# Decoder layer with a grouped state-space mixer and quantised feature stage

A Trainium2 kernel in raw Bass, and a series of changes to it. Each change is traced through the code, then its result is given.

The kernel runs eight groups of eight steps, with the first and last group unrolled and the six between in a `Fori` loop on each engine. SP loads weights and decay rows; ACT and Pool split the weights into high and low parts; PE projects them into alternating `ps_in` banks, with a few early tiles in `ps_o`, and multiplies decays by turned inputs into `ps_y`. DVE and ACT apply the convolution, gating and scaling, and PE accumulates the output projection in `ps_o`. A step projects its own tiles while it also handles tiles one, two and three steps old, through `lagged`. Counting semaphores order everything across engines and guard every reuse of the rings `e`, `hid`, `z`, `z_hi` and `wo_lo`.

## The inputs

The reference program's inputs, by name, type and shape:

~~~text
x: float32 [2, 256, 512]
ctx_4096: float32 [2, 512, 512]
L0_attn_norm_w: float32 [512]
L0_attn_in_proj_w: float32 [18560, 512]
L0_attn_conv_w: float32 [10240, 4]
L0_attn_conv_b: float32 [10240]
L0_attn_dt_bias: float32 [128]
L0_attn_A_log: float32 [128]
L0_attn_Dp: float32 [128]
L0_attn_gnorm_w: float32 [8192]
L0_attn_out_proj_w: float32 [512, 8192]
L0_xattn_x1_scale: float32 [1]
L0_xattn_x1_zp: float32 [1]
L0_xattn_x2_scale: float32 [1]
L0_xattn_x2_zp: float32 [1]
L0_ffn_up: float32 [16, 32, 128]
L0_ffn_down: float32 [16, 128, 32]
L0_ffn_perm: int32 [512]
~~~

## The kernel

This version passes the check below. Parts that the changes do not touch are left out, as marked.

~~~python
from contextlib import ExitStack
import concourse.bass as bass
from concourse import mybir
F32 = mybir.dt.float32
F32R = mybir.dt.float32r
BF16 = mybir.dt.bfloat16
I32 = mybir.dt.int32
ALU = mybir.AluOpType
ACT = mybir.ActivationFunctionType
P = 128
BATCH, SEQ, D = 2, 256, 512
TOK = BATCH * SEQ
TT = TOK // P
DK = D // P
GROUPS, HEADS, HD = 8, 128, 64
GH = HEADS // GROUPS
INNER = HEADS * HD
GC = INNER // GROUPS
CT = GC // P
STEPS = GROUPS * CT
TAPS = 4
PAR = TAPS + 1
NIN = 2 + 2 * CT
NCONV = 2 + CT
LEAD = 2
EPS = 1e-5
W_RING, RAW_RING = 6, 6
WO_RING, RAWO_RING = 4, 2
E_RING = 4
MASKED = -1e30
CTX = 512
FH, FD, FM = 16, 32, 128
MAGIC = 1.5 * 2.0 ** 23
B_STEP, C_STEP = 3, 5
def wait(eng, sem, value):
    if isinstance(value, int) and value <= 0:
        return
    eng.wait_ge(sem, value)
def is_first(n):
    return isinstance(n, int) and n == 0
def is_last(n):
    return isinstance(n, int) and n == GROUPS - 1
def step_tiles(n, t):
    extra = {B_STEP: ["B"], C_STEP: ["C"]}.get(t, [])
    return [("h", t), ("g", t)] + ([] if is_last(n) else [(x, t) for x in extra])
def body_tiles(n):
    return [tile for t in range(CT) for tile in step_tiles(n, t)]
def tile_index(n, tile):
    return LEAD + NIN * n + body_tiles(n).index(tile)
def conv_index(n, tile):
    return LEAD + NCONV * n + [x for x in body_tiles(n) if x[0] != "g"].index(tile)
def param_slot(tile):
    return {"B": 0, "C": 1}.get(tile[0], 2 + tile[1])
def lagged(n, t, lag):
    return (n, t - lag) if t >= lag else (n - 1, t - lag + CT)
def before_start(n, t):
    return isinstance(n, int) and n < 0
def decoder_layer(nc, x, ctx_in, w_in, w_dt, w_out, conv_first, conv_par, norm_w, dt_bias, a_log, d_skip,
                  gnorm, quant, up, down, perm, perm_by_part, out):
    acs_dram = nc.dram_tensor("acs_rows", [HEADS, 3, BATCH, P], F32, kind="Internal").ap()
    with ExitStack() as ctx:
        def sb(name, shape, dt=F32):
            return ctx.enter_context(nc.sbuf_tensor(name, shape, dt))
        def psum(name, shape):
            return ctx.enter_context(nc.psum_tensor(name, shape, F32))
        def sem(name):
            return ctx.enter_context(nc.semaphore(name))
# ... lines 68 to 160 left out
        s_zhi = sem("z_hi_done")
        s_zlo = sem("z_lo_done")
        s_sq = sem("square_done")
        s_sqs = sem("square_sum_done")
# ... lines 165 to 253 left out
        def out_bank(t):
            return ps_o[:, t, :]
        def feature_bank(k):
            return (ps_in[:, 0, :], ps_in[:, 1, :], ps_y[:, :], ps_t[:, :])[k]
        def wide_bank(i):
            return ps_o[:, i % 4, :]
        def w_slot(n, tile):
            return (LEAD + body_tiles(n).index(tile)) % W_RING
        def raw_count(n, tile):
            return (NIN // RAW_RING * 16) * n + 16 * ((LEAD + body_tiles(n).index(tile)) // RAW_RING + 1)
        def early(n, tile):
            return is_first(n) and tile_index(n, tile) < 8
        def in_bank(n, tile):
            i = LEAD + body_tiles(n).index(tile)
            if early(n, tile):
                return (ps_in[:, 0, :], ps_in[:, 1, :], ps_o[:, 0, :], ps_o[:, 1, :])[i % 4]
            return ps_in[:, i % 2, :]
        def conv_dst(tile):
            return {"B": bc[:, 0, :], "C": bc[:, 1, :]}.get(tile[0], hid[:, tile[1] % 4, :])
        def conv_order(n, tile):
            return LEAD + [a for a in body_tiles(n) if a[0] != "g"].index(tile)
        block = ctx.enter_context(nc.Block())
        @block.sync
        def _(sp):
# ... lines 278 to 287 left out
            def load_in(n, tile):
                j = tile_index(n, tile)
                wait(sp, s_lo, j - RAW_RING + 1)
                sp.dma_start(raw[:, w_slot(n, tile), :], w_in[bass.ds(j, 1), :, :].rearrange("a p c -> (a p) c"))\
                  .then_inc(s_raw[w_slot(n, tile)], 16)
            def load_out(m, q):
                wait(sp, s_olo, CT * m + q - RAWO_RING + 1)
                sp.dma_start(rawo[:, q % RAWO_RING, :], w_out[bass.ds(CT * m + q, 1), :, :]
                             .rearrange("a p c -> (a p) c")).then_inc(s_rawo[q % RAWO_RING], 16)
            def load_rows(m, q):
                u = CT * m + q
                wait(sp, s_y, u - E_RING + 1)
                row = acs_dram[bass.ds(2 * u, 2), :, :, :].rearrange("h k b i -> (h k b i)")
                sp.dma_start(e[:, q % E_RING, :, :, :, :].rearrange("p h k b i -> p (h k b i)"),
                             row.partition_broadcast(P)).then_inc(s_rows[q % E_RING], 16)
            def load_context(c):
                wait(sp, s_q2, c - 1)
                sp.dma_start(craw[:, c % 2, :], ctx_in[c // DK, (c % DK) * P:(c % DK + 1) * P, :])\
                  .then_inc(s_ctx[c % 2], 16)
            def step(n, t):
                if not (is_first(n) and t < 2) and not (is_last(n) and t == CT - 1):
                    load_rows(*((n, t + 1) if t + 1 < CT else (n + 1, 0)))
                ahead = (n, t + 2) if t + 2 < CT else (n + 1, t + 2 - CT)
                if not (is_last(n) and t + 2 >= CT):
                    for tile in step_tiles(*ahead):
                        load_in(ahead[0], tile)
                if is_first(n):
# ... lines 315 to 329 left out
                    if t < 3:
                        return
                load_out(*lagged(n, t, 1))
            for tile in step_tiles(0, 0) + step_tiles(0, 1):
                load_in(0, tile)
# ... lines 335 to 352 left out
        def _(pool):
            pool.memset(half[:, :, :], -0.5).then_inc(s_pp, 1)
            pool.memset(ident[:, :], 0.0).then_inc(s_pp, 1)
            pool.memset(sel[:, :], 1.0).then_inc(s_pp, 1)
            pool.wait_ge(s_pp, 3)
            pool.affine_select(out=ident[:, :], in_=ident[:, :], compare_op=ALU.not_equal, fill=1.0, base=0,
                               pattern=[[-1, P]], channel_multiplier=1).then_inc(s_pp, 1)
            pool.affine_select(out=sel[:, :], in_=sel[:, :], compare_op=ALU.is_ge, fill=0.0, base=0,
                               pattern=[[1, P]], channel_multiplier=-HD).then_inc(s_pp, 1)
            pool.wait_ge(s_pp, 5)
            pool.affine_select(out=sel[:, :], in_=sel[:, :], compare_op=ALU.is_ge, fill=0.0, base=HD - 1,
                               pattern=[[-1, P]], channel_multiplier=HD).then_inc(s_pp, 1)
            pool.iota(iota_row[:, :], [[1, D]], base=0, channel_multiplier=0,
                      allow_small_or_imprecise_dtypes=True).then_inc(s_iota, 1)
            pool.iota(dcol[:, :], [[P, DK]], base=0, channel_multiplier=1,
                      allow_small_or_imprecise_dtypes=True).then_inc(s_iota, 1)
            pool.wait_ge(s_var, 2)
            pool.tensor_tensor(rstds[:, :, :], rstds[:, :, :], half[:, :, :], ALU.pow).then_inc(s_rst, 1)
            pool.wait_ge(s_pa, 2)
            pool.tensor_tensor(wo_lo[:, dt_slot, :], wdt_raw, wo_hi[:, dt_slot, :].bitcast(F32),
                               ALU.subtract).then_inc(s_dtw, 1)
            def split(j, slot):
                pool.wait_ge(s_hi, j + 1)
                wait(pool, s_in, j - W_RING + 1)
                pool.tensor_tensor(w_lo[:, slot, :], raw[:, slot, :], w_hi[:, slot, :].bitcast(F32),
                                   ALU.subtract).then_inc(s_lo, 1)
            def split_in(n, tile):
                split(tile_index(n, tile), w_slot(n, tile))
            def split_out(m, q):
                u = CT * m + q
                pool.wait_ge(s_ohi, u + 1)
                wait(pool, s_ou, u - WO_RING + 1)
                pool.tensor_tensor(wo_lo[:, q % WO_RING, :], rawo[:, q % RAWO_RING, :],
                                   wo_hi[:, q % WO_RING, :].bitcast(F32), ALU.subtract).then_inc(s_olo, 1)
            def rows_arrived(m, q):
                pool.wait_ge(s_rows[q % E_RING], 16 * (CT // E_RING * m + q // E_RING + 1))
            def mask_rows(m, q):
                for k in (0, 2):
                    d = e[:, q % E_RING, :, k, :, :]
                    last = pool.affine_select(out=d, in_=d, compare_op=ALU.is_ge, fill=MASKED, base=0,
                                              pattern=[[0, 2], [0, BATCH], [1, P]], channel_multiplier=-1)
                last.then_inc(s_msk, 1)
            def decays_off(m, q):
                u = CT * m + q
                pool.wait_ge(s_exp, 2 * u + 1)
                if q == 0:
                    pool.wait_ge(s_gm, 2 * m + 2)
                o = e[:, q % E_RING, :, 1, :, :].rearrange("p h b i -> p h (b i)")
                pool.tensor_tensor(o, o, gm[:, 1, :, :].rearrange("p b i -> p (b i)").unsqueeze(1)
                                   .broadcast_to([P, 2, BATCH * P]), ALU.mult).then_inc(s_mb, 1)
            def add_square(m, q):
                pool.wait_ge(s_sq, CT * m + q + 1)
                if q > 1:
                    pool.wait_ge(s_sqs, (CT - 1) * m + q - 1)
                pool.tensor_tensor(sqsum[:, :], sqsum[:, :], sq[:, :], ALU.add).then_inc(s_sqs, 1)
            def group_rms(m):
                pool.wait_ge(s_ms, m + 1)
                pool.tensor_tensor(rgrp[:, :], ssum[:, :], half[:, 0, :], ALU.pow).then_inc(s_r, 1)
            def context(c):
                pool.wait_ge(s_ctx[c % 2], 16 * (c // 2 + 1))
                if c == 0:
                    pool.wait_ge(s_qd, 1)
                a = craw[:, c % 2, :]
                pool.tensor_scalar(a, a, qd[:, 1:2], qs[:, 3:4], ALU.mult, ALU.add).then_inc(s_cs, 1)
                pool.wait_ge(s_cs, c + 1)
                pool.tensor_scalar(a, a, 0.0, 255.0, ALU.max, ALU.min).then_inc(s_cc, 1)
                pool.wait_ge(s_cc, c + 1)
                pool.tensor_scalar(q2[:, c, :], a, MAGIC, -(MAGIC + 128.0), ALU.add, ALU.add).then_inc(s_q2, 1)
            def start_residual(k):
                pool.wait_ge(s_u, k + 1)
                pool.tensor_tensor(res[:, k, :], res[:, k, :], u_in[:, k, :], ALU.add).then_inc(s_res, 1)
            def step(n, t):
                if t == 2 and not is_first(n):
                    group_rms(n - 1)
                ahead = (n, t + 1) if t + 1 < CT else (n + 1, 0)
                tiles = [] if is_last(n) and t + 1 == CT else step_tiles(*ahead)
                lead = is_first(n) and t < 3
                if tiles:
                    split_in(ahead[0], tiles[0])
                m, q = lagged(n, t, 2)
                if q and not lead:
                    add_square(m, q)
                if tiles:
                    split_in(ahead[0], tiles[1])
                if is_first(n) and t == 2:
                    rows_arrived(0, 0)
                    mask_rows(0, 0)
                    rows_arrived(0, 1)
                    mask_rows(0, 1)
                    decays_off(0, 0)
                if not (is_first(n) and t < 2):
                    decays_off(*lagged(n, t, 1))
                    rows_arrived(n, t)
                    split_out(m, q)
                    mask_rows(n, t)
                if len(tiles) > 2:
                    split_in(ahead[0], tiles[2])
                if is_first(n):
                    if t == 0:
                        for k in range(TT):
                            start_residual(k)
                    context(t)
            for j in range(2):
                split(j, j)
            for tile in step_tiles(0, 0):
                split_in(0, tile)
            for t in range(CT):
                step(0, t)
            with pool.Fori(1, GROUPS - 1) as n:
                for t in range(CT):
                    step(n, t)
            for t in range(CT):
                step(GROUPS - 1, t)
            last_m = GROUPS - 1
            add_square(last_m, CT - 2)
            split_out(last_m, CT - 2)
            decays_off(last_m, CT - 1)
            split_out(last_m, CT - 1)
            add_square(last_m, CT - 1)
            pool.wait_ge(s_iota, 2)
            pool.wait_ge(s_pk, 2)
            pool.wait_ge(s_in, LEAD + NIN * GROUPS - 2)
            for k in range(DK):
                pool.tensor_scalar(take[:, k, :], perm_row[:, :], dcol[:, k:k + 1], None, ALU.is_equal)\
                    .then_inc(s_tp, 1)
                pool.tensor_scalar(put[:, k, :], iota_row[:, :], perm_col[:, k:k + 1], None, ALU.is_equal)\
                    .then_inc(s_tp, 1)
            group_rms(last_m)
            for k, tiles in enumerate((slice(0, 2), slice(2, 4), slice(0, 2), slice(2, 4))):
                pool.wait_ge(s_ev, k + 1)
                pool.tensor_tensor(rstd[:, tiles], rstd[:, tiles], half[:, 0, tiles], ALU.pow).then_inc(s_ep, 1)
# ... lines 484 to 490 left out
        def _(act):
            def cast(j, slot, loaded):
                act.wait_ge(s_raw[slot], loaded)
                wait(act, s_in, j - W_RING + 1)
                act.activation(w_hi[:, slot, :], raw[:, slot, :], ACT.Copy).then_inc(s_hi, 1)
            def cast_in(n, tile):
                cast(tile_index(n, tile), w_slot(n, tile), raw_count(n, tile))
            def cast_out(m, q):
                act.wait_ge(s_rawo[q % RAWO_RING], (CT // RAWO_RING * 16) * m + 16 * (q // RAWO_RING + 1))
                wait(act, s_ou, CT * m + q - WO_RING + 1)
                act.activation(wo_hi[:, q % WO_RING, :], rawo[:, q % RAWO_RING, :], ACT.Copy).then_inc(s_ohi, 1)
            def tap0(n, tile):
                act.wait_ge(s_in, tile_index(n, tile) + 1)
                if tile == ("h", 0):
                    act.wait_ge(s_curc, n + 2)
                if tile[0] == "h":
                    wait(act, s_z1, CT * n + tile[1] - 3)
                else:
                    act.wait_ge(s_sc, 2 * n + 2)
                at = param_slot(tile) * PAR
                act.activation(conv_dst(tile), in_bank(n, tile), ACT.Identity, scale=curc[:, at + 3:at + 4],
                               bias=curc[:, at + 4:at + 5]).then_inc(s_tap0, 1)
            def tanh_of(c, order, dst):
                act.wait_ge(s_taps, c + 1)
                wait(act, s_conv, c - 1)
                act.activation(th[:, order % 2, :], dst, ACT.Tanh, scale=0.5).then_inc(s_cth, 1)
            def conv_tanh(n, tile):
                tanh_of(conv_index(n, tile), conv_order(n, tile), conv_dst(tile))
            def gate_tanh(m, q):
                act.wait_ge(s_in, tile_index(m, ("g", q)) + 1)
                wait(act, s_gate, CT * m + q)
                act.activation(gth[:, :], in_bank(m, ("g", q)), ACT.Tanh, scale=0.5).then_inc(s_gth, 1)
            def exps(m, q):
                u = CT * m + q
                act.wait_ge(s_msk, u + 1)
                if q == 0:
                    act.wait_ge(s_curg, 2 * m + 2)
                for late in (0, 1):
                    for hh in range(2):
                        for b in range(BATCH):
                            h = 2 * q + hh
                            a = e[:, q % E_RING, hh, 2, b, :] if late else e[:, q % E_RING, hh, 0:2, b, :]
                            last = act.activation(a, a, ACT.Exp, bias=nag[:, 2 * b + late, h:h + 1])
                    last.then_inc(s_exp, 1)
            def z_high_and_square(m, q):
                u = CT * m + q
                act.wait_ge(s_z, u + 1)
                wait(act, s_ou, u - 3)
                act.activation(z_hi[:, q % 4, :], z[:, q % 2, :], ACT.Copy,
                               scale=curs[:, CT + q:CT + q + 1]).then_inc(s_zhi, 1)
                if q == 0:
                    wait(act, s_ss, m)
                else:
                    wait(act, s_sqs, (CT - 1) * m + q - 1)
                act.activation(sqsum[:, :] if q == 0 else sq[:, :], z[:, q % 2, :], ACT.Square).then_inc(s_sq, 1)
            def dt_exp():
                act.wait_ge(s_dtv, 1)
                act.activation(sp_e, sp_a, ACT.Exp, scale=-1.0).then_inc(s_dta, 1)
            def dt_log():
                act.wait_ge(s_dtv, 2)
                act.activation(sp_l, sp_w, ACT.Ln).then_inc(s_dta, 1)
                act.preload_act_table(ACT.Exp)
                act.wait_ge(s_dta, 2)
                act.activation(sp_r, sp_l, ACT.Exp, scale=-1.0).then_inc(s_dta, 1)
            def step(n, t):
                ahead = (n, t + 1) if t + 1 < CT else (n + 1, 0)
                tiles = [] if is_last(n) and t + 1 == CT else step_tiles(*ahead)
                extra = {B_STEP + 1: ("B", B_STEP), C_STEP + 1: ("C", C_STEP)}.get(t)
                extra = None if is_last(n) else extra
                lead = is_first(n) and t < 3
                m, q = lagged(n, t, 2)
                if not (is_first(n) and t == 0):
                    gate_tanh(*lagged(n, t, 1))
                if tiles:
                    cast_in(ahead[0], tiles[0])
                if extra:
                    tap0(n, extra)
                if not lead:
                    z_high_and_square(m, q)
                if tiles:
                    cast_in(ahead[0], tiles[1])
                tap0(n, ("h", t))
                if extra:
                    conv_tanh(n, extra)
                if not lead:
                    exps(*lagged(n, t, 1))
                conv_tanh(n, ("h", t))
                if is_first(n) and t == 2:
                    exps(0, 0)
                    exps(0, 1)
                    z_high_and_square(0, 0)
                if not (is_first(n) and t < 2):
                    cast_out(m, q)
                if len(tiles) > 2:
                    cast_in(ahead[0], tiles[2])
            act.wait_ge(s_wdt, 16)
            act.activation(wo_hi[:, dt_slot, :], wdt_raw, ACT.Copy).then_inc(s_pa, 1)
            act.wait_ge(s_par, 16 * 8)
            act.activation(hcol[:, 2:3], hcol[:, 1:2], ACT.Exp).then_inc(s_pa, 1)
            cast(0, 0, 16)
            act.wait_ge(s_nT, TT)
            for k in range(DK):
                act.activation(h_hi[:, k, :], ps_o[:, k, :], ACT.Copy, scale=nw[:, k:k + 1]).then_inc(s_nhi, 1)
            cast(1, 1, 16)
            cast_in(0, ("h", 0))
            dt_exp()
            act.wait_ge(s_in, 1)
            act.activation(bc[:, 0, :], ps_in[:, 0, :], ACT.Identity, scale=conv0[:, 3:4], bias=conv0[:, 4:5])\
               .then_inc(s_tap0, 1)
            cast_in(0, ("g", 0))
            dt_log()
            act.wait_ge(s_in, 2)
            act.activation(bc[:, 1, :], ps_in[:, 1, :], ACT.Identity, scale=conv0[:, PAR + 3:PAR + 4],
                           bias=conv0[:, PAR + 4:PAR + 5]).then_inc(s_tap0, 1)
            for c in range(2):
                tanh_of(c, c, bc[:, c, :])
            for t in range(CT):
                step(0, t)
            with act.Fori(1, GROUPS - 1) as n:
                for t in range(CT):
                    step(n, t)
# ... lines 612 to 614 left out
            gate_tanh(last_m, CT - 1)
            z_high_and_square(last_m, CT - 2)
            exps(last_m, CT - 1)
            cast_out(last_m, CT - 2)
            cast_out(last_m, CT - 1)
            z_high_and_square(last_m, CT - 1)
            act.preload_act_table(ACT.Gelu)
            for t in range(TT):
# ... lines 623 to 650 left out
        def _(dve):
            chain = [0]
            def step_of(ins):
                chain[0] += 1
                ins.then_inc(s_v, 1)
                dve.wait_ge(s_v, chain[0])
# ... lines 657 to 690 left out
            def dt_abs():
                dve.wait_ge(s_dt, 1)
                step_of(dve.tensor_scalar(sp_v, ps_y[:, :], hcol[:, 0:1], None, ALU.add))
                dve.scalar_tensor_tensor(sp_a, sp_v, -1.0, sp_v, ALU.mult, ALU.max).then_inc(s_dtv, 1)
            def dt_w():
                dve.wait_ge(s_dta, 1)
                dve.tensor_scalar(sp_w, sp_e, 1.0, None, ALU.add).then_inc(s_dtv, 1)
                dve.wait_ge(s_dtv, 2)
                step_of(dve.tensor_scalar(sp_a, sp_w, -1.0, None, ALU.add))
                step_of(dve.tensor_tensor(sp_c, sp_e, sp_a, ALU.subtract))
# ... lines 701 to 710 left out
            def dt_keep():
                dve.wait_ge(s_dtt, 1)
                dve.tensor_scalar(naT[:, :, :], ps_t[:, :].rearrange("p (c h) -> p c h", c=TT), -1.0, None,
                                  ALU.mult).then_inc(s_dtT, 1)
                dve.wait_ge(s_dtt, 2)
                dve.tensor_scalar(dtT[:, :, :], ps_y[:, :].rearrange("p (c h) -> p c h", c=TT), 0.5, None,
                                  ALU.mult).then_inc(s_dtT, 1)
                dve.wait_ge(s_dtT, 2)
            def skip_params():
                dve.wait_ge(s_skip, 1)
                step_of(dve.tensor_scalar(skipgn[:, :, 0:CT], ps_t[:, 0:GROUPS * CT]
                                          .rearrange("p (g t) -> p g t", g=GROUPS), 0.5, None, ALU.mult))
# ... lines 723 to 742 left out
            def silu_of(c, order, dst):
                dve.wait_ge(s_cth, c + 1)
                dve.scalar_tensor_tensor(dst, th[:, order % 2, :], 1.0, dst, ALU.add, ALU.mult).then_inc(s_conv, 1)
            def taps(n, tile):
                taps_of(conv_index(n, tile), conv_dst(tile), in_bank(n, tile), curc, param_slot(tile) * PAR)
            def conv_silu(n, tile):
                silu_of(conv_index(n, tile), conv_order(n, tile), conv_dst(tile))
            def gated(m, q):
                dve.wait_ge(s_gth, CT * m + q + 1)
                dve.scalar_tensor_tensor(gate[:, q % 4, :], gth[:, :], 1.0, in_bank(m, ("g", q)), ALU.add, ALU.mult)\
                   .then_inc(s_gate, 1)
            def turned(m, q):
                u = CT * m + q
                dve.wait_ge(s_t, u + 1)
                wait(dve, s_y, u - 1)
                dve.tensor_tensor(
                    hdt[:, q % 2, :, :].rearrange("p c (h d) -> p c h d", h=2),
                    ps_t[:, :].rearrange("p (c h d) -> p c h d", c=TT, h=2),
                    dtg[:, :, 2 * q:2 * q + 2].unsqueeze(3).broadcast_to([P, TT, 2, HD]),
                    ALU.mult).then_inc(s_tf, 1)
            def masked_scores(n):
                wait(dve, s_mb, CT * n)
                dve.wait_ge(s_sc, 2 * n + 1)
                src = ps_t[:, :].rearrange("p (b i) -> p b i", b=BATCH)
                dve.tensor_scalar(gm[:, 0:2, :, :].rearrange("p k b i -> p b k i"),
                                  src.rearrange("p b (k i) -> p b k i", k=2), 0.25, None, ALU.mult).then_inc(s_gm, 1)
                dve.wait_ge(s_sc, 2 * n + 2)
                dve.tensor_scalar(gm[:, 2, :, :].rearrange("p b i -> p (b i)"), ps_y[:, 0:BATCH * P], 0.25, None,
                                  ALU.mult).then_inc(s_gm, 1)
            def decays_diagonal(m, q):
                u = CT * m + q
                dve.wait_ge(s_exp, 2 * u + 2)
                if q == 0:
                    dve.wait_ge(s_gm, 2 * m + 2)
                a = e[:, q % E_RING, :, 0::2, :, :].rearrange("p h k b i -> p h k (b i)")
                g = gm[:, 0::2, :, :].rearrange("p k b i -> p k (b i)").unsqueeze(1)\
                    .broadcast_to([P, 2, 2, BATCH * P])
                dve.tensor_tensor(a, a, g, ALU.mult).then_inc(s_ma, 1)
            def conv_params(n):
                wait(dve, s_tap0, LEAD + NCONV * n)
                dve.tensor_copy(curc[:, :], convp[:, bass.ds(n, 1), :].rearrange("p a c -> p (a c)"))\
                   .then_inc(s_curc, 1)
                dve.wait_ge(s_curc, n + 2)
            def group_params(n):
                wait(dve, s_exp, 2 * CT * n)
                wait(dve, s_tf, CT * n)
                dve.tensor_copy(dtg[:, :, :], dtT[:, :, bass.ds(n * GH, GH)]).then_inc(s_curg, 1)
                dve.tensor_copy(nag[:, :, :], naT[:, :, bass.ds(n * GH, GH)]).then_inc(s_curg, 1)
                dve.wait_ge(s_curg, 2 * n + 2)
            def ssd_params(m):
                wait(dve, s_zhi, CT * m)
                dve.tensor_copy(curs[:, :], skipgn[:, bass.ds(m, 1), :].rearrange("p a c -> p (a c)"))\
                   .then_inc(s_curs, 1)
                dve.wait_ge(s_curs, m + 1)
            def skip_and_gate(m, q):
                u = CT * m + q
                dve.wait_ge(s_y, u + 1)
                wait(dve, s_sq, u - 1)
                dve.scalar_tensor_tensor(z[:, q % 2, :], hid[:, q % 4, :], curs[:, q:q + 1], ps_y[:, :],
                                         ALU.mult, ALU.add).then_inc(s_z1, 1)
                dve.wait_ge(s_z1, u + 1)
                dve.tensor_tensor(z[:, q % 2, :], z[:, q % 2, :], gate[:, q % 4, :], ALU.mult).then_inc(s_z, 1)
            def z_low(m, q):
                u = CT * m + q
                dve.wait_ge(s_zhi, u + 1)
                wait(dve, s_ou, u - 3)
                dve.scalar_tensor_tensor(z_lo[:, q % 4, :], z[:, q % 2, :], curs[:, CT + q:CT + q + 1],
                                         z_hi[:, q % 4, :].bitcast(F32), ALU.mult, ALU.subtract).then_inc(s_zlo, 1)
            def mean_square(m):
                dve.wait_ge(s_ss, m + 1)
                dve.tensor_scalar(ssum[:, :], ps_t[:, 0:TT], 1.0 / (4 * GC), EPS, ALU.mult, ALU.add)\
                   .then_inc(s_ms, 1)
            def add_output(t):
                dve.scalar_tensor_tensor(res[:, t, :], out_bank(t), rgrp[:, t:t + 1], res[:, t, :],
                                         ALU.mult, ALU.add).then_inc(s_of, 1)
            def step(n, t):
                extra = {B_STEP + 1: ("B", B_STEP), C_STEP + 1: ("C", C_STEP)}.get(t)
                extra = None if is_last(n) else extra
                lead = is_first(n) and t < 3
                m, q = lagged(n, t, 2)
                if t == 0:
                    conv_params(n)
                if t == 2:
                    if not is_first(n):
                        mean_square(n - 1)
                    ssd_params(n)
                if not lead:
                    skip_and_gate(m, q)
                if not (is_first(n) and t == 0):
                    gated(*lagged(n, t, 1))
                if extra:
                    taps(n, extra)
                if not lead:
                    z_low(m, q)
                taps(n, ("h", t))
                if extra:
                    conv_silu(n, extra)
                if not lead:
                    turned(*lagged(n, t, 1))
                conv_silu(n, ("h", t))
                if is_first(n) and t == 1:
                    dt_keep()
                    group_params(0)
                if is_first(n) and t == 2:
                    masked_scores(0)
                    turned(0, 0)
                    decays_diagonal(0, 0)
                    turned(0, 1)
                    decays_diagonal(0, 1)
                    skip_and_gate(0, 0)
                    z_low(0, 0)
                if not lead:
                    decays_diagonal(*lagged(n, t, 1))
                if t == 0 and not is_first(n):
                    group_params(n)
                    masked_scores(n)
                if t == 2 and not is_first(n):
                    dve.wait_ge(s_r, n)
                    dve.wait_ge(s_ou, CT * n)
                    for k in range(TT):
                        if is_first(n - 1):
                            dve.wait_ge(s_res, TT)
                        add_output(k)
            dve.tensor_copy(curc[:, 0:2 * PAR], conv0[:, :]).then_inc(s_curc, 1)
            dt_abs()
            taps_of(0, bc[:, 0, :], ps_in[:, 0, :], conv0, 0)
            dt_w()
            taps_of(1, bc[:, 1, :], ps_in[:, 1, :], conv0, PAR)
            dt_sum()
            for c in range(2):
                silu_of(c, c, bc[:, c, :])
            skip_params()
            quant_params()
            for t in range(CT):
                step(0, t)
            with dve.Fori(1, GROUPS - 1) as n:
                for t in range(CT):
                    step(n, t)
            for t in range(CT):
                step(GROUPS - 1, t)
            last_m = GROUPS - 1
            skip_and_gate(last_m, CT - 2)
            gated(last_m, CT - 1)
            turned(last_m, CT - 1)
            decays_diagonal(last_m, CT - 1)
            z_low(last_m, CT - 2)
            skip_and_gate(last_m, CT - 1)
            z_low(last_m, CT - 1)
            mean_square(last_m)
            def variance(tiles):
# ... lines 893 to 899 left out
            def statistics(t):
                dve.bn_stats(stats[:, t, :], res[:, t, :]).then_inc(s_v, 1)
                chain[0] += 1
            def quant_scales(tiles):
                two = slice(tiles[0], tiles[0] + 2)
                step_of(dve.tensor_scalar(qa[:, two], rstd[:, two], qd[:, 0:1], None, ALU.mult))
                step_of(dve.tensor_tensor(qb[:, two], mv[:, two, 0], qa[:, two], ALU.mult))
                dve.tensor_scalar(qb[:, two], qb[:, two], -1.0, qs[:, 1:2], ALU.mult, ALU.add).then_inc(s_aff, 1)
            def round_norm(t):
                dve.wait_ge(s_x1, t + 1)
                step_of(dve.tensor_scalar(e1[:, t, :], e1[:, t, :], 0.0, 255.0, ALU.max, ALU.min))
                dve.tensor_scalar(q1[:, t, :], e1[:, t, :], MAGIC, -(MAGIC + 128.0), ALU.add, ALU.add)\
                   .then_inc(s_q1, 1)
# ... lines 913 to 971 left out
        def _(pe):
            def split3(dst, lhs, rhs, first, last):
                (lh, ll), (rh, rl) = lhs, rhs
                pe.matmul(dst, lh, rh, start=first, stop=False)
                pe.matmul(dst, lh, rl, start=False, stop=False)
                return pe.matmul(dst, ll, rh, start=False, stop=last)
# ... lines 978 to 1013 left out
            def project(n, tile):
                bank_taken_from(n, tile)
                project_tile(tile_index(n, tile), w_slot(n, tile), in_bank(n, tile))
            def dt_turn():
                pe.wait_ge(s_dtv, 3)
                pe.wait_ge(s_v, 2 * TT + 8)
                for part, bank in ((acs, ps_t), (dt_h, ps_y)):
                    for t in range(TT):
                        last = pe.transpose(bank[:, t * P:(t + 1) * P], part[:, t * P:(t + 1) * P], ident[:, :])
                    last.then_inc(s_dtt, 1)
            def turn(m, q):
                u = CT * m + q
                pe.wait_ge(s_conv, conv_index(m, ("h", q)) + 1)
                wait(pe, s_tf, u)
                if q == 0:
                    pe.wait_ge(s_gm, 2 * m + 1)
                if q == 1:
                    wait(pe, s_ms, m)
                for c in range(TT):
                    last = pe.transpose(ps_t[:, c * P:(c + 1) * P], hid[:, q % 4, c * P:(c + 1) * P], ident[:, :])
                last.then_inc(s_t, 1)
            def scores(n):
                pe.wait_ge(s_conv, LEAD + NCONV * n)
                wait(pe, s_tf, CT * n)
                if is_first(n):
                    pe.wait_ge(s_dtT, 2)
                for b in range(BATCH):
                    at = b * SEQ
                    last = pe.matmul(ps_t[:, at:at + SEQ], bc[:, 0, at:at + P], bc[:, 1, at:at + SEQ],
                                     start=True, stop=True)
                last.then_inc(s_sc, 1)
                wait(pe, s_z1, CT * n - 1)
                for b in range(BATCH):
                    at = b * SEQ + P
                    last = pe.matmul(ps_y[:, b * P:(b + 1) * P], bc[:, 0, at:at + P], bc[:, 1, at:at + P],
                                     start=True, stop=True)
                last.then_inc(s_sc, 1)
            def outputs(m, q):
                u = CT * m + q
                pe.wait_ge(s_tf, u + 1)
                pe.wait_ge(s_ma, u + 1)
                pe.wait_ge(s_mb, u + 1)
                wait(pe, s_z1, u)
                if q == CT - 1 and not is_last(m):
                    pe.wait_ge(s_gm, 2 * m + 4)
                if isinstance(u, int) and u == 0:
                    pe.wait_ge(s_gm, 2)
                for b in range(BATCH):
                    at = b * SEQ
                    for half_seq in range(2):
                        for hh in range(2):
                            rows_ = slice(HD * hh, HD * (hh + 1))
                            w = hdt[:, q % 2, 2 * b + half_seq, HD * hh:HD * (hh + 1)]
                            if half_seq == 0:
                                last = pe.matmul(ps_y[rows_, at:at + SEQ], w, e[:, q % E_RING, hh, 0:2, b, :],
                                                 start=True, stop=False, skip_group_check=True)
                            else:
                                last = pe.matmul(ps_y[rows_, at + P:at + SEQ], w, e[:, q % E_RING, hh, 2, b, :],
                                                 start=False, stop=True, skip_group_check=True)
                last.then_inc(s_y, 1)
            def token_sums(m):
                pe.wait_ge(s_sqs, (CT - 1) * (m + 1))
                pe.wait_ge(s_tf, min(CT * (m + 1) + 1, STEPS) if isinstance(m, int) else CT * (m + 1) + 1)
                for t in range(TT):
                    last = pe.matmul(ps_t[:, t:t + 1], sqsum[:, t * P:(t + 1) * P], ones[:, :],
                                     start=True, stop=True)
                last.then_inc(s_ss, 1)
            def out_tile(m, q):
                u = CT * m + q
                pe.wait_ge(s_zlo, u + 1)
                pe.wait_ge(s_olo, u + 1)
                if is_first(m) and q == 0:
                    pe.wait_ge(s_taps, conv_index(0, ("h", 2)) + 1)
                    pe.wait_ge(s_gate, 3)
                for t in range(TT):
                    cols = slice(t * P, (t + 1) * P)
                    if q == 0:
                        wait(pe, s_of, TT * m - TT + t + 1)
                    last = split3(out_bank(t), (z_hi[:, q % 4, cols], z_lo[:, q % 4, cols]),
                                  (wo_hi[:, q % WO_RING, :], wo_lo[:, q % WO_RING, :]), q == 0, q == CT - 1)
                    if is_last(m) and q == CT - 1 and t == 1:
                        last.then_inc(s_oin, 1)
                last.then_inc(s_ou, 1)
            def step(n, t):
                tiles = step_tiles(n, t)
                lead = is_first(n) and t < 3
                if t == 2 and not is_first(n):
                    token_sums(n - 1)
                if not lead:
                    outputs(*lagged(n, t, 2))
                project(n, tiles[0])
                if is_first(n) and t == 1:
                    dt_turn()
                if is_first(n) and t == 2:
                    scores(0)
                    turn(0, 0)
                if not lead:
                    turn(*lagged(n, t, 1))
                    if t == 0:
                        scores(n)
                    out_tile(*lagged(n, t, 3))
                for tile in tiles[1:]:
                    project(n, tile)
                if is_first(n) and t == 2:
                    turn(0, 1)
                    outputs(0, 0)
            project_tile(0, 0, ps_in[:, 0, :])
            project_tile(1, 1, ps_in[:, 1, :])
            for t in range(CT):
                step(0, t)
            with pe.Fori(1, GROUPS - 1) as n:
                for t in range(CT):
                    step(n, t)
            for t in range(CT):
                step(GROUPS - 1, t)
            last_m = GROUPS - 1
            outputs(last_m, CT - 2)
            turn(last_m, CT - 1)
            out_tile(last_m, CT - 3)
            pe.wait_ge(s_q2, BATCH * DK)
            pe.wait_ge(s_taps, LEAD + NCONV * GROUPS - 2)
            pe.wait_ge(s_gate, STEPS)
            for b in range(BATCH):
                for k in range(DK):
                    last = pe.matmul(ps_in[:, b, :], ones_b[:, :], q2[:, b * DK + k, :],
                                     start=(k == 0), stop=(k == DK - 1))
            last.then_inc(s_cq, 1)
            outputs(last_m, CT - 1)
            out_tile(last_m, CT - 2)
            token_sums(last_m)
            out_tile(last_m, CT - 1)
            pe.wait_ge(s_z1, STEPS)
            pe.wait_ge(s_ms, GROUPS)
            for t in range(TT):
                pe.wait_ge(s_q1, t + 1)
# ... lines 1149 to 1153 left out
            def product(t, ks):
                for k in ks:
                    last = pe.matmul(out_bank(t), q1T[:, k, t * P:(t + 1) * P], q2[:, (t // 2) * DK + k, :],
                                     start=(k == 0), stop=(k == DK - 1), skip_group_check=True)
                return last
# ... lines 1159 to 1218 left out
_INS = ["x", "ctx", "w_in", "w_dt", "w_out", "conv_first", "conv_par", "norm_w", "dt_bias", "a_log", "d_skip",
# ... lines 1220 to 1223 left out
    def tiles(rows):
        r = rows.reshape(-1, P, DK, P)
        return r.transpose(0, 3, 2, 1)
# ... lines 1227 to 1261 left out
def kernel(**inputs):
# ... lines 1263 to 1268 left out
    for name in _INS:
        a = np.ascontiguousarray(laid[name])
        arrays[f"in_{name}"] = a
        args.append(nc.dram_tensor(f"in_{name}", a.shape, mybir.dt.from_np(a.dtype), kind="ExternalInput").ap())
    args.append(nc.dram_tensor("out_x", (TOK, D), F32, kind="ExternalOutput").ap())
# ... lines 1274 to 1277 left out
~~~

## The check

Each version is built for the chip and then run in the instruction-level simulator with its race detector on. The run must end, and the outputs must be finite and agree with the reference within bounds. A version can fail by a data race (a PSUM bank conflict among them), a semaphore race, a deadlock, NaN or inf, wrong values, a read of memory that it has not written, or a refusal by the build. The simulator fills memory that was never written with NaN and refuses most reads of bytes that still belong to an earlier tile.

## Change 1, to the kernel above

~~~diff
--- before.py
+++ after.py
@@ -839,6 +839,7 @@
                     conv_silu(n, extra)
                 if not lead:
                     turned(*lagged(n, t, 1))
+                    skip_and_gate(m, q)
                 conv_silu(n, ("h", t))
                 if is_first(n) and t == 1:
                     dt_keep()
~~~

The change adds a call of `skip_and_gate(m, q)` after `turned` in the DVE `step`, and leaves the earlier call in place. Two things are to be checked: whether `s_z1` and `s_z` still reach each awaited count only when the tile that count stands for is finished, and whether `z`, `ps_y` and `hid` may still be written and read for tile `(m, q)` at the added call.

For tile u = `CT * m + q`, `skip_and_gate` waits for `s_z1` u + 1 between its write and its read of `z`. That works while each tile raises the count once. In step (0, 3) the tile is (0, 1): `s_z1` is 1 after (0, 0), and the earlier call raises it to 2. The added call writes `z[:, 1, :]` again, then waits for 2, which is already there. Its `tensor_tensor` can read `z` while the `scalar_tensor_tensor` ahead of it is unfinished. The Trainium skill's page "VectorE: DVE Perf Modes" says that such a read-after-write on one engine is not safe without a semaphore.

At the second place, `ps_y` still holds (0, 1), since `outputs(0, 2)` waits for `s_ma` 3 from `decays_diagonal(0, 2)`, issued behind the added call. `hid[:, 1, :]` is next written by `tap0(0, ("h", 5))`, behind `gate_tanh(0, 4)`, which needs `s_gate` 4 from DVE's next step.

The surplus `s_z` 3 also lets ACT take (0, 2) too early, but the unordered read of `z` comes a step sooner.

Verdict: it fails with a data race.

Result: the version failed with a data race.

~~~text
RaceCondition: Single-core race (core 0)
READ(z) without proper synchronization with prior op WRITE(z) which is DVE instruction #96, but this READ is only synchronized with DVE instructions through #93.
Prior Instruction I-2545 : DVE TensorScalarPtr wait:S[y_ready]>=2 out=[dt.float32@z_set+512:[[1024, 128], [1, 512]]] in=[dt.float32@hid_set+512:[[2048, 128], [1, 512]], dt.float32@curs_set+1:[[16, 128], [1, 1]], dt.float32@ps_y_set:[[512, 128], [1, 512]]] op0=AluOpType.mult reverse0=False op1=AluOpType.add reverse1=False apply_transpose=False is_tensor_scalar_addr=False is_scalar_tensor_tensor=True is_tensor_tensor_scan=False negate_second_output=False  update:S[y_free]++1
[cut]
~~~

## Change 2, to the kernel above

~~~diff
--- before.py
+++ after.py
@@ -430,8 +430,6 @@
                 if tiles:
                     split_in(ahead[0], tiles[0])
                 m, q = lagged(n, t, 2)
-                if q and not lead:
-                    add_square(m, q)
                 if tiles:
                     split_in(ahead[0], tiles[1])
                 if is_first(n) and t == 2:
@@ -447,6 +445,8 @@
                     mask_rows(n, t)
                 if len(tiles) > 2:
                     split_in(ahead[0], tiles[2])
+                if q and not lead:
+                    add_square(m, q)
                 if is_first(n):
                     if t == 0:
                         for k in range(TT):
@@ -565,8 +565,6 @@
                     cast_in(ahead[0], tiles[0])
                 if extra:
                     tap0(n, extra)
-                if not lead:
-                    z_high_and_square(m, q)
                 if tiles:
                     cast_in(ahead[0], tiles[1])
                 tap0(n, ("h", t))
@@ -575,6 +573,8 @@
                 if not lead:
                     exps(*lagged(n, t, 1))
                 conv_tanh(n, ("h", t))
+                if not lead:
+                    z_high_and_square(m, q)
                 if is_first(n) and t == 2:
                     exps(0, 0)
                     exps(0, 1)
@@ -791,6 +791,7 @@
                 dve.wait_ge(s_curg, 2 * n + 2)
             def ssd_params(m):
                 wait(dve, s_zhi, CT * m)
+                wait(dve, s_zlo, CT * m)
                 dve.tensor_copy(curs[:, :], skipgn[:, bass.ds(m, 1), :].rearrange("p a c -> p (a c)"))\
                    .then_inc(s_curs, 1)
                 dve.wait_ge(s_curs, m + 1)
@@ -826,19 +827,16 @@
                     if not is_first(n):
                         mean_square(n - 1)
                     ssd_params(n)
-                if not lead:
-                    skip_and_gate(m, q)
                 if not (is_first(n) and t == 0):
                     gated(*lagged(n, t, 1))
                 if extra:
                     taps(n, extra)
-                if not lead:
-                    z_low(m, q)
                 taps(n, ("h", t))
                 if extra:
                     conv_silu(n, extra)
                 if not lead:
                     turned(*lagged(n, t, 1))
+                    skip_and_gate(m, q)
                 conv_silu(n, ("h", t))
                 if is_first(n) and t == 1:
                     dt_keep()
@@ -852,6 +850,7 @@
                     skip_and_gate(0, 0)
                     z_low(0, 0)
                 if not lead:
+                    z_low(m, q)
                     decays_diagonal(*lagged(n, t, 1))
                 if t == 0 and not is_first(n):
                     group_params(n)
~~~

The change moves `add_square`, `z_high_and_square`, `skip_and_gate` and `z_low` later in their engines' steps, and makes `ssd_params` also wait on `s_zlo`. Two things are to be checked: whether the waits on `s_y`, `s_z`, `s_zhi` and `s_sq` form no cycle in the new orders, and whether `scores` and the next `outputs` still write `ps_y` only after `skip_and_gate` has read it.

Take tile u = `CT * m + q` in the step where it is `lagged(n, t, 2)`. PE's `outputs` opens the step, behind `token_sums` at t == 2, whose counts come from step (n, 1), and waits for `s_tf`, `s_ma`, `s_mb` u + 1 and `s_z1` u, all raised in the step before. Ahead of `skip_and_gate` DVE has `gated`, `taps`, an extra tile's `conv_silu` and `turned`, fed by ACT's `gate_tanh`, `tap0` and `conv_tanh` and PE's `turn`; none waits for `s_z`, `s_zhi` or `s_sq` of u. ACT's `conv_tanh` calls need `taps` that precede `skip_and_gate`. So `s_z` reaches u + 1, then `z_high_and_square` feeds `z_low` and `add_square`. The new `s_zlo` wait, which holds the copy into `curs` until `z_low(m - 1, 7)` has read it, asks for 8m, and that call is in step (m, 1).

The instruction of `skip_and_gate` that reads `ps_y` raises `s_z1`. `outputs` waits for `s_z1` u, which the previous tile gives. `scores(n)` waits for 8n - 1, given by (n - 1, 6) in DVE's step (n, 0) behind `turned(n - 1, 7)`; PE issues `turn(n - 1, 7)` ahead of `scores`. `outputs(n - 1, 7)` also waits for `s_gm` 2n + 2, after `masked_scores(n)` has read `ps_y`.

Verdict: it passes the check.

Result: the version passed the check.

## Change 3, to the kernel above

~~~diff
--- before.py
+++ after.py
@@ -384,9 +384,8 @@
                 wait(pool, s_ou, u - WO_RING + 1)
                 pool.tensor_tensor(wo_lo[:, q % WO_RING, :], rawo[:, q % RAWO_RING, :],
                                    wo_hi[:, q % WO_RING, :].bitcast(F32), ALU.subtract).then_inc(s_olo, 1)
-            def rows_arrived(m, q):
+            def mask_rows(m, q):
                 pool.wait_ge(s_rows[q % E_RING], 16 * (CT // E_RING * m + q // E_RING + 1))
-            def mask_rows(m, q):
                 for k in (0, 2):
                     d = e[:, q % E_RING, :, k, :, :]
                     last = pool.affine_select(out=d, in_=d, compare_op=ALU.is_ge, fill=MASKED, base=0,
@@ -435,14 +434,11 @@
                 if tiles:
                     split_in(ahead[0], tiles[1])
                 if is_first(n) and t == 2:
-                    rows_arrived(0, 0)
                     mask_rows(0, 0)
-                    rows_arrived(0, 1)
                     mask_rows(0, 1)
                     decays_off(0, 0)
                 if not (is_first(n) and t < 2):
                     decays_off(*lagged(n, t, 1))
-                    rows_arrived(n, t)
                     split_out(m, q)
                     mask_rows(n, t)
                 if len(tiles) > 2:
~~~

The change folds the `s_rows` wait of `rows_arrived` into the start of `mask_rows`, so that in a regular step `split_out` comes before that wait. Two things are to be checked: whether every `mask_rows` call waits for the `s_rows` count of its own `e` slot before `affine_select` touches it, and whether `split_out` needs nothing that the earlier `s_rows` wait ensured.

`load_rows(m, q)` fills slot `q % E_RING` of `e` and adds 16 to `s_rows[q % E_RING]`. A slot serves two tiles per group, so tile (m, q) is in at 16 * (2m + q // 4 + 1); the Trainium skill's page "DMA: Bandwidth & Descriptors" says the full 16 means that all data has landed. That wait is now the first line of `mask_rows`, with the same `m` and `q` that select the slot. The calls for (0, 0), (0, 1) and (n, t) each had their own `rows_arrived`, and each now carries the wait itself.

`split_out` reads `rawo` and `wo_hi`, writes `wo_lo`, and does not touch `e`. Its `s_ohi` u + 1 comes from `cast_out`, which waited on `s_rawo` for the same slot. Its `s_ou` u - 3 shows that `out_tile` four tiles earlier has finished with `wo_lo[:, q % WO_RING, :]`.

In a regular step ACT reaches that `cast_out` through `exps(*lagged(n, t, 1))`, whose `s_msk` count Pool raised in its previous step. `mask_rows` already followed `split_out`, so no instruction waits for more than it did.

Verdict: it passes the check.

Result: the version passed the check.
